# A change to a kernel

A Trainium2 kernel in raw Bass. Each change is traced through the code before it is run; then its result is given, and at the end why.

## The inputs

From the reference program:

~~~python
kernel_name = 'mk_prb_d1_jaxref_r4_3783dc'
_drawn_inputs = setup_inputs
def setup_inputs(seed: int=0):
    np.random.seed(seed)
    _w = jnp.asarray
    def _L0_attn_setup():
        import jax, jax.numpy as jnp
        import numpy as np
        DIM = 256
        H = 16
        HD = DIM // H
        BS = 64
        SPARSITY = 0.95
        SCALE = HD ** (-0.5)
        key = jax.random.key(seed)
        k1, k2, k3 = jax.random.split(key, 3)
        B, N = (2, 512)
        x = jax.random.normal(k1, (B, N, DIM), jnp.float32)
        qkv_w = jax.random.normal(k2, (3 * DIM, DIM), jnp.float32) * DIM ** (-0.5)
        proj_w = jax.random.normal(k3, (DIM, DIM), jnp.float32) * DIM ** (-0.5)
        proj_b = jnp.zeros((DIM,), jnp.float32)
        return {'x': x, 'qkv_w': qkv_w, 'proj_w': proj_w, 'proj_b': proj_b}
    _L0_attn_in = _L0_attn_setup()
    def _L0_ffn_setup():
        import jax, jax.numpy as jnp
        import numpy as np
        B, S, D = (2, 512, 256)
        E, K, F = (16, 2, 128)
        FS = 256
        key = jax.random.key(seed)
        ks = jax.random.split(key, 8)
        def w(k, shape, fan_in):
            return jax.random.normal(k, shape, jnp.float32) / np.sqrt(fan_in).astype(np.float32)
        return {'x': jax.random.normal(ks[0], (B, S, D), jnp.float32), 'Wr': w(ks[1], (D, E), D), 'Wg': w(ks[2], (E, D, F), D), 'Wu': w(ks[3], (E, D, F), D), 'Wd': w(ks[4], (E, F, D), F), 'Sg': w(ks[5], (D, FS), D), 'Su': w(ks[6], (D, FS), D), 'Sd': w(ks[7], (FS, D), FS)}
    _L0_ffn_in = _L0_ffn_setup()
    _d = {'L0_attn_x': _L0_attn_in['x'], 'L0_attn_qkv_w': _L0_attn_in['qkv_w'], 'L0_attn_proj_w': _L0_attn_in['proj_w'], 'L0_attn_proj_b': _L0_attn_in['proj_b'], 'L0_ffn_Wr': _L0_ffn_in['Wr'], 'L0_ffn_Wg': _L0_ffn_in['Wg'], 'L0_ffn_Wu': _L0_ffn_in['Wu'], 'L0_ffn_Wd': _L0_ffn_in['Wd'], 'L0_ffn_Sg': _L0_ffn_in['Sg'], 'L0_ffn_Su': _L0_ffn_in['Su'], 'L0_ffn_Sd': _L0_ffn_in['Sd']}
    _x0 = _d['L0_attn_x']
    _d['L0_attn_x'] = jax.random.normal(jax.random.fold_in(jax.random.key(seed), 1), (16, 512, 256), dtype=_x0.dtype)
    del _x0
    return _d
def setup_inputs(seed=0):
    import zlib
    import numpy as np
    out = dict(_drawn_inputs(seed))
    spreads = {'L0_attn_proj_b': (0.0, 0.1)}
    factors = {}
    for name, (base, spread) in spreads.items():
        noise = np.random.default_rng([zlib.crc32(name.encode()), seed]).standard_normal(out[name].shape)
        drawn = base * np.exp(spread * noise) if base else spread * noise
        out[name] = jnp.asarray(drawn.astype(out[name].dtype))
    for name, factor in factors.items():
        out[name] = (out[name] * factor).astype(out[name].dtype)
    return out
~~~

## The kernel

This version passes the check below. Parts that the changes do not touch are left out, as marked.

~~~python
from contextlib import ExitStack
import concourse.bass as bass
from concourse import mybir
ALU = mybir.AluOpType
ACT = mybir.ActivationFunctionType
AX = mybir.AxisListType.X
F32 = mybir.dt.float32
F32R = mybir.dt.float32r
I32 = mybir.dt.int32
P = 128
MASKED = -float(2 ** 100)
LN_EPS = 1e-5
class Order:
    def __init__(self, engine, sem, base=0):
        self.engine, self.sem, self.base, self.n = engine, sem, base, 0
# ... lines 16 to 20 left out
def f32(ap):
    return ap.bitcast(F32)
class Shapes:
    def __init__(self, x, qkv_wT, Wr, Wg, Sg):
        self.B, self.N, self.D = x.shape
        self.T = self.B * self.N
        self.KD = self.D // P
        self.TB = self.N // P
# ... lines 29 to 31 left out
        self.H, self.HD = 16, self.D // 16
        self.BS = 64
        self.M = self.N // self.BS
# ... lines 35 to 38 left out
def phase_route(nc, sh, dram, keep):
    B, N, D, KD, TB, NT, E = sh.B, sh.N, sh.D, sh.KD, sh.TB, sh.NT, sh.E
    ST, M = sh.SLOT_TILES, sh.M
    with ExitStack() as ctx:
        def sb(name, shape, dt=F32):
            return ctx.enter_context(nc.sbuf_tensor(name, shape, dt))
        def ps(name, shape=(P, 512)):
            return ctx.enter_context(nc.psum_tensor(name, list(shape), F32))
        def sem(name):
            return ctx.enter_context(nc.semaphore(name))
# ... lines 49 to 75 left out
        before = sb("before", [P, P])
# ... lines 77 to 85 left out
        exp_ready = sem("exp_ready")
# ... lines 87 to 109 left out
        def _(sp):
# ... lines 111 to 115 left out
            def step(b, i, load):
                ready, at, nxt = sp.snap(b + 1), sp.snap(b), sp.snap(b + 2)
# ... lines 118 to 129 left out
        def route_pairs(order):
# ... lines 131 to 152 left out
            v.tensor_tensor(r["pairs"][:].rearrange("p (e t) -> p t e", e=E), r["hot0"][:], r["hot1"][:],
                            ALU.add).then_inc(pairs_ready, 1)
# ... lines 155 to 169 left out
            do(v.scalar_tensor_tensor(out=r["base"][:], in0=r["begin"][:], scalar=float(P), in1=ahead[:, :, 0],
                                      op0=ALU.mult, op1=ALU.subtract))
# ... lines 172 to 181 left out
                do(v.tensor_reduce(r["slot"][:, j, :], r["cand"][:], AX, ALU.add))
            do(v.tensor_copy(keep["slot"][:], r["slot"][:]))
# ... lines 184 to 193 left out
            Q, G, W = ST // 2, sh.GATE_LAG, sh.DOWN_LAG
# ... lines 195 to 203 left out
        def _(pool):
# ... lines 205 to 220 left out
            nc.gpsimd.affine_select(out=keep["ident"][:], in_=keep["ident"][:], compare_op=ALU.not_equal, fill=1.0,
                                    base=0, pattern=[[-1, P]], channel_multiplier=1).then_inc(ident_made, 1)
            nc.gpsimd.affine_select(out=before[:], in_=before[:], compare_op=ALU.is_gt, fill=0.0,
                                    base=0, pattern=[[1, P]], channel_multiplier=-1).then_inc(ident_made, 1)
# ... lines 225 to 335 left out
                nc.tensor.matmul(ps_before[c][:], before[:], route["pairs"][:, cols], start=True, stop=True)
                last = nc.tensor.matmul(ps_all[c][:], ones[:], route["pairs"][:, cols], start=True, stop=True)
# ... lines 338 to 365 left out
def past(b, n):
    return not isinstance(b, int) or b >= n
# ... lines 368 to 381 left out
def phase_shared(nc, sh, dram, keep):
    B, N, D, KD, TB, NT, FS = sh.B, sh.N, sh.D, sh.KD, sh.TB, sh.NT, sh.FS
    M, BS, H, HD = sh.M, sh.BS, sh.H, sh.HD
    HG = P // HD
    KF = FS // P
    with ExitStack() as ctx:
        def sb(name, shape, dt=F32):
            return ctx.enter_context(nc.sbuf_tensor(name, shape, dt))
        def sem(name):
            return ctx.enter_context(nc.semaphore(name))
        def two(name, shape, dt=F32):
            return [sb(f"{name}{i}", shape, dt) for i in range(2)]
# ... lines 394 to 405 left out
        hh = [two(f"sh_hh{f}_", [P, N], F32R) for f in range(KF)]
        hl = [two(f"sh_hl{f}_", [P, N], F32R) for f in range(KF)]
        ps_gu = [[ctx.enter_context(nc.psum_tensor(f"sh_ps_gu{f}{g}", [P, N], F32)) for g in range(2)]
# ... lines 409 to 430 stand in the diff
        x_here = [sem(f"sh_x_here{i}") for i in range(2)]
# ... lines 432 to 449 left out
        def _(sp):
            for g, w in enumerate((dram["Sg"], dram["Su"])):
                sp.dma_start(w_in[:, :, g, :], w.rearrange("(k p) f -> p k f", p=P)).then_inc(w_here, 16)
            sp.dma_start(wd_in[:], dram["Sd"].rearrange("(k p) d -> p k d", p=P)).then_inc(w_here, 16)
            sp.dma_start(bias[:], dram["proj_b"].broadcast_to([P, D])).then_inc(w_here, 16)
            sp.dma_start(qkv_in[:], dram["qkv_wT"].rearrange("(k p) d -> p k d", p=P)[:, :, 0:2 * D]).then_inc(qkv_here, 16)
            for i in range(2):
                sp.dma_start(x_in[i][:], one(x_tok[i:i + 1])).then_inc(x_here[i], 16)
            def store_x(b, i):
                ready, at = (b + 1, b) if isinstance(b, int) else (sp.snap(b + 1), sp.snap(b))
                sp.wait_ge(xh_ready, ready)
                sp.wait_ge(xl_ready, ready)
# ... lines 462 to 472 stand in the diff
                sp.dma_start(one(part_tok[bass.ds(at, 1)]), part[i][:]).then_inc(part_stored[i], 16)
            def load(b, i):
                used, at = (b - 1, b) if isinstance(b, int) else (sp.snap(b - 1), sp.snap(b))
                sp.wait_ge(xb_ready, used)
                sp.dma_start(x_in[i][:], one(x_tok[bass.ds(at, 1)])).then_inc(x_here[i], 16)
# ... lines 478 to 482 left out
            with sp.Fori(2, B // 2) as h:
                for i in range(2):
# ... lines 485 to 512 stand in the diff
            def step(h, i):
                if past(h, 2):
                    pool.wait_ge(in_table[i], (h // 2 if isinstance(h, int) else h_half[0]) * (2 * G * 16))
                nc.gpsimd.tensor_copy(stage_place[i][:], keep["place"][:, :, bass.ds(h * G, G)]).then_inc(staged, 1)
                nc.gpsimd.tensor_copy(stage_token[i][:], keep["token"][:, bass.ds(h * G, G)]).then_inc(staged, 1)
# ... lines 518 to 532 left out
            for i in range(2):
                pool.wait_ge(in_table[i], (S // 2) * 2 * G * 16)
        @block.scalar
        def _(act):
            act.wait_ge(w_here, 64)
            nc.scalar.copy(w_part[0][:], w_in[:])
            nc.scalar.copy(wd_part[0][:], wd_in[:]).then_inc(w_high, 1)
            def high_x(b, i, before):
                if past(b, 2):
# ... lines 542 to 554 stand in the diff
                    act.wait_ge(gs_ready, KF * b - KF + f + 1)
                nc.scalar.activation(th[f][:], ps_gu[f][0][:], ACT.Tanh, scale=0.5).then_inc(tanh_ready, 1)
            def high_h(b, i, f):
# ... lines 558 to 560 left out
                nc.scalar.copy(hh[f][i][:], hid[f][:]).then_inc(hh_ready, 1)
            def step(b, hb, i):
                if not isinstance(b, int) or b < B - 1:
                    high_x(b + 1, 1 - i, hb + i)
                for f in range(KF):
# ... lines 566 to 573 stand in the diff
            with act.Fori(2, B // 2 - 1) as h:
                for i in range(2):
# ... lines 576 to 596 stand in the diff
                order = Order(dve, select_order)
                dve.wait_ge(c_in_psum, 1)
                order.done(nc.vector.tensor_reduce(c_top[:], ps_c[:], AX, ALU.max))
                order.wait()
                order.done(nc.vector.tensor_tensor(kept[:], ps_c[:], c_top[:].unsqueeze(2).broadcast_to([P, B, M]), ALU.is_ge))
# ... lines 602 to 608 stand in the diff
                    dve.wait_ge(gu_in_psum, KF * b - KF)
                    dve.wait_ge(x_stored[i], 32 * before)
                nc.vector.tensor_tensor(xl[i][:], keep["xT"][:, :, bass.ds(b * N, N)], f32(xh[i][:]),
                                        ALU.subtract).then_inc(xl_ready, 1)
            def hidden(b, f):
                dve.wait_ge(tanh_ready, KF * b + f + 1)
                nc.vector.scalar_tensor_tensor(out=gs[f][:], in0=th[f][:], scalar=1.0, in1=ps_gu[f][0][:],
                                               op0=ALU.add, op1=ALU.mult).then_inc(gs_ready, 1)
# ... lines 617 to 620 left out
                nc.vector.scalar_tensor_tensor(out=hid[f][:], in0=gs[f][:], scalar=0.5, in1=ps_gu[f][1][:],
                                               op0=ALU.mult, op1=ALU.mult).then_inc(hid_ready, 1)
# ... lines 623 to 625 left out
            def add_bias(b, hb, i):
                dve.wait_ge(x_here[i], 16 * hb + 16)
# ... lines 628 to 661 left out
        def _(pe):
# ... lines 663 to 669 left out
            def block_scores():
                pe.wait_ge(sums_ready, 1)
# ... lines 672 to 678 stand in the diff
            def gate_up(b, i):
# ... lines 680 to 708 left out
def phase_experts(nc, sh, dram, keep):
    D, KD, E, F, ST = sh.D, sh.KD, sh.E, sh.F, sh.SLOT_TILES
# ... lines 711 to 713 left out
    with ExitStack() as ctx:
        def sb(name, shape, dt=F32):
            return ctx.enter_context(nc.sbuf_tensor(f"ex_{name}", shape, dt))
        def ps(name, shape):
            return ctx.enter_context(nc.psum_tensor(f"ex_{name}", shape, F32))
        def sem(name):
            return ctx.enter_context(nc.semaphore(f"ex_{name}"))
# ... lines 721 to 757 left out
        def _(sp):
# ... lines 759 to 770 left out
            def step(p, i):
                i = i % 2
                at = p * (2 * P) if isinstance(p, int) else sp.snap(p * (2 * P))
                ready = p + 1 if isinstance(p, int) else sp.snap(p + 1)
# ... lines 775 to 795 left out
        def _(act):
# ... lines 797 to 824 left out
            half = [None]
# ... lines 826 to 874 left out
        def _(pe):
# ... lines 876 to 914 left out
            group = [None]
# ... lines 916 to 939 left out
def phase_attention(nc, sh, dram, keep):
    B, N, D, KD, TB, H, HD, M = sh.B, sh.N, sh.D, sh.KD, sh.TB, sh.H, sh.HD, sh.M
    G = 4
    Q = H // G
# ... lines 944 to 950 stand in the diff
    U = B * J
    WORK = ((1, "qk", 0), (2, "top", 0), (3, "qk", 1), (5, "o", 0), (7, "turn", 0), (9, "turn", 1), (10, "top", 1),
            (11, "qk", 2), (13, "o", 1), (15, "qk", 3), (17, "final", 0), (18, "top", 2), (19, "final", 1), (21, "o", 2),
            (23, "v", 0), (25, "v", 1), (26, "top", 3), (29, "o", 3))
    with ExitStack() as ctx:
        def sb(name, shape, dt=F32):
            return ctx.enter_context(nc.sbuf_tensor(f"at_{name}", shape, dt))
        def ps(name, shape):
            return ctx.enter_context(nc.psum_tensor(f"at_{name}", shape, F32))
        def sem(name):
            return ctx.enter_context(nc.semaphore(f"at_{name}"))
        ring = [ps(f"ring{i}", [P, 2, N]) for i in range(RING)]
        ps_pv = ps("ps_pv", [P, N])
        ps_work = ps("ps_work", [P, N])
        stack = [[sb(f"stack{s}{r}", [P, 4, N], F32R) for r in range(3)] for s in range(2)]
        pt = [sb(f"pt{t}", [P, G, N]) for t in range(TB)]
        w_part, wp_part = keep["qkv_part"], keep["proj_part"]
        vx = [sb(f"vx{i}", [P, TB, H, 2 * HD]) for i in range(3)]
        xh, xl = sb("xh", [P, KD, N], F32R), sb("xl", [P, KD, N], F32R)
# ... lines 970 to 976 stand in the diff
        on_raw = [sb(f"on_raw{c}", [P, N]) for c in range(KD)]
        on_part = [sb(f"on_part{x}", [P, KD, N], F32R) for x in range(2)]
        part = sb("part", [P, TB, D])
# ... lines 980 to 986 stand in the diff
            sem("qk_in_psum"), sem("raw_ready"), sem("split_high"), sem("split_ready"))
        qk_out = [sem(f"qk_out{g}") for g in range(KD)]
        stack_here = [sem(f"stack_here{g}") for g in range(KD)]
        s_in_psum, s_max = sem("s_in_psum"), sem("s_max")
        top_in_psum, top_high, top_low = sem("top_in_psum"), sem("top_high"), sem("top_low")
        top_here = [sem(f"top_here{i}") for i in range(2)]
        st_in_psum, exp_ready = sem("st_in_psum"), sem("exp_ready")
# ... lines 994 to 996 left out
        on_in_psum, turn_ready, on_high, on_low = sem("on_in_psum"), sem("turn_ready"), sem("on_high"), sem("on_low")
# ... lines 998 to 1003 stand in the diff
        one = lambda ap: ap.rearrange("o p t d -> (o p) t d")
# ... lines 1005 to 1017 left out
        def at(j, first, last):
# ... lines 1019 to 1023 left out
        def group(c, q):
            return (2 * c + q // 2) % 3
        @block.sync
        def _(sp):
            def val(x):
                return x if isinstance(x, int) else sp.snap(x)
            def load_x(b):
                here, used = val(b), val(2 * b)
                if past(b, 1):
                    sp.wait_ge(v_in_psum, used)
# ... lines 1034 to 1081 stand in the diff
                sp.dma_start(one(out_tok[bass.ds(here, 1)]), part[:]).then_inc(out_stored, 16)
            def load_part(b):
                here, stored = val(b), val(16 * b)
                if past(b, 1):
# ... lines 1086 to 1126 stand in the diff
        @block.gpsimd
# ... lines 1128 to 1133 stand in the diff
            for i in range(3):
                nc.gpsimd.memset(vx[i][:], 0.0).then_inc(ones_made, 1)
            pool.wait_ge(ones_made, 4)
# ... lines 1137 to 1149 stand in the diff
                                        ALU.subtract).then_inc(split_ready, 1)
            def split_on(b, c):
# ... lines 1152 to 1157 stand in the diff
                                        ALU.subtract).then_inc(on_low, 1)
            def gather_y(b):
                if past(b, 1):
                    pool.wait_ge(added, 4 * b)
                nc.gpsimd.tensor_copy(stage[:], keep["slot"][:, :, bass.ds(TB * b, TB)]).then_inc(staged, 1)
                pool.wait_ge(staged, 1)
# ... lines 1164 to 1169 stand in the diff
            def add_y(b):
                pool.wait_ge(y_here, 2 * TB * 16 * (b + 1))
                for j in range(2):
                    nc.gpsimd.tensor_tensor(
                        yg[j][:], yg[j][:],
                        keep["weight"][:, j, bass.ds(TB * b, TB)].unsqueeze(2).broadcast_to([P, TB, D]),
                        ALU.mult).then_inc(added, 1)
                pool.wait_ge(part_here, 16 * b + 16)
# ... lines 1178 to 1187 stand in the diff
                    split_on(b - 1, 0)
# ... lines 1189 to 1199 left out
        def _(act):
            def raw_qk(b, which):
                act.wait_ge(qk_in_psum, QK * b + which + 1)
                if past(b, 1) or which >= 2:
                    act.wait_ge(split_ready, QK * b + which - 1)
                nc.scalar.copy(qk_raw[which % 2][:], ps_work[:]).then_inc(raw_ready, 1)
            def take_v(b, c, o):
                act.wait_ge(v_in_psum, 2 * b + o + 1)
                nc.scalar.copy(vx[c][:, 2 * o:2 * o + 2, :, 0:HD],
                               ps_work[:].rearrange("p (t h d) -> p t h d", t=2, h=H)).then_inc(v_ready, 1)
            def raw_on(b, c):
# ... lines 1211 to 1213 left out
                nc.scalar.copy(on_raw[c][:], ps_work[:]).then_inc(turn_ready, 1)
            def take_pv(u):
# ... lines 1216 to 1218 left out
                nc.scalar.copy(o_unit[:], ps_pv[:]).then_inc(pv_ready, 1)
            def exp_pair(b, c, j):
                n, t, pair = J * b + j, j % HALF // 2, j % 2
                act.wait_ge(st_in_psum, n + 1)
                if pair == 0 and past(n, HALF):
# ... lines 1224 to 1230 stand in the diff
                take_v(0, 0, o)
            def body(b, c, first=False, last=False):
                for j in range(J):
# ... lines 1234 to 1249 left out
        def _(dve):
            v = nc.vector
            def max_pair(b, slot, m, u, k):
# ... lines 1253 to 1257 left out
                v.tensor_reduce(cols[:, :, TB * pair + t], slot[0][:], AX, ALU.max).then_inc(s_max, 1)
            def take_top(u, q, past_use):
                i = q % 2
# ... lines 1261 to 1269 stand in the diff
                dve.wait_ge(ot_in_psum, u + 1)
                o = ps_work[:].rearrange("p (t g c) -> p t g c", t=TB, g=G)
                if past(u, 1):
                    dve.wait_ge(on_ready, u)
                v.reciprocal(rec[:], o[:, :, :, HD]).then_inc(rec_ready, 1)
# ... lines 1275 to 1277 left out
                v.tensor_tensor(on[:, :, q * G * HD:(q + 1) * G * HD].rearrange("p t (g d) -> p t g d", g=G),
                                o[:, :, :, 0:HD], rec[:].unsqueeze(3).broadcast_to([P, TB, G, HD]),
                                ALU.mult).then_inc(on_ready, 1)
            def add_final(b, o):
                dve.wait_ge(added, 4 * (b + 1))
                dve.wait_ge(fin_in_psum, 2 * b + o + 1)
                rows = part[:, 2 * o:2 * o + 2, :].rearrange("p t d -> p (t d)")
                v.tensor_tensor(rows, ps_work[:], rows, ALU.add).then_inc(fin_ready, 1)
# ... lines 1286 to 1289 left out
            def body(b, c, first=False, last=False):
                for j in range(J):
                    q = j // HALF
                    if not (last and q >= 2):
                        max_pair(b, (s_slot(c, j), q % 2), J * b + j + 2 * HALF, Q * b + q + 2, j % HALF)
# ... lines 1295 to 1301 stand in the diff
                            take_o(b - 1, Q - 1)
# ... lines 1303 to 1309 left out
        def _(pe):
            def qk(b, which):
# ... lines 1312 to 1340 left out
            def top_by_query(u, q):
                pe.wait_ge(s_max, HALF * u + HALF)
                nc.tensor.transpose(ps_work[0:G * TB, 0:P], top[q % 2][:], keep["ident"][:]).then_inc(top_in_psum, 1)
# ... lines 1344 to 1348 left out
            def work_free(b, name, which):
                if name == "qk":
                    pe.wait_ge(raw_ready, QK * (b + 1) + which + 1)
                elif name == "v":
                    pe.wait_ge(v_ready, 2 * (b + 1) + which + 1)
                elif name == "top":
                    pe.wait_ge(top_low, Q * b + which + 2)
                elif name == "o":
                    pe.wait_ge(on_ready, Q * b + which)
# ... lines 1358 to 1360 left out
                    pe.wait_ge(fin_ready, 2 * b + (which - 1))
# ... lines 1362 to 1368 stand in the diff
                    last = nc.tensor.matmul(slot[:, half, :], stack[0][r][rows, pl, t * P:(t + 1) * P],
                                            stack[1][r][rows, pl, :], start=True, stop=True)
                last.then_inc(s_in_psum, 1)
# ... lines 1372 to 1378 stand in the diff
                    last = nc.tensor.matmul(slot[:, half, :], stack[1][r][rows, pl, t * P:(t + 1) * P],
                                            stack[0][r][rows, pl, :], start=True, stop=True)
                last.then_inc(st_in_psum, 1)
            def pv(b, c, q, t):
                u = Q * b + q
                pe.wait_ge(exp_ready, 2 * (TB * u + t + 1))
# ... lines 1385 to 1389 left out
                for g in range(G):
# ... lines 1391 to 1397 stand in the diff
                qk(0, which)
            for o in range(2):
                pe.wait_ge(*((v_ready, 1) if o else (raw_ready, QK)))
# ... lines 1401 to 1408 left out
            def body(b, c, first=False, last=False):
                for j in range(J):
                    q, n = j // HALF, J * b + j
                    ahead = not (last and q >= 2)
                    if isinstance(n, int) and n + 2 * HALF - 2 >= U:
                        pe.wait_ge(exp_ready, n - 2)
                    else:
                        pe.wait_ge(s_max, n + 2 * HALF - 1)
# ... lines 1417 to 1427 left out
                    for name, which in at(j, first, last):
                        earlier = [w for k, *w in WORK if present(*w, first, last)]
                        here = earlier.index([name, which])
# ... lines 1431 to 1450 left out
            pe.wait_ge(on_ready, Q * B - 1)
            o_by_token(Q * B - 1)
            for c in range(KD):
                pe.wait_ge(*((turn_ready, KD * (B - 1) + 1) if c else (on_ready, Q * B)))
# ... lines 1455 to 1458 left out
def build(nc, x, qkv_wT, proj_wT, proj_b, Wr, Wg, Wu, Wd, Sg, Su, Sd, out, phases=9):
    sh = Shapes(x, qkv_wT, Wr, Wg, Sg)
    dram = dict(x=x, qkv_wT=qkv_wT, proj_wT=proj_wT, proj_b=proj_b, Wr=Wr, Wg=Wg, Wu=Wu, Wd=Wd, Sg=Sg, Su=Su,
                Sd=Sd, out=out)
    def scratch(name, shape, dt=F32):
        dram[name] = nc.dram_tensor(f"scratch_{name}", list(shape), dt, kind="Internal").ap()
# ... lines 1465 to 1476 stand in the diff
        keep = dict(
            ident=sb("ident", [P, P]),
            slot=sb("slot", [P, 2, sh.NT], I32),
# ... lines 1480 to 1485 stand in the diff
            keep["xT"] = inner.enter_context(nc.sbuf_tensor("xT_all", [P, sh.KD, sh.T], F32))
            keep["xsum"] = inner.enter_context(nc.sbuf_tensor("xsum", [P, sh.KD, sh.B * sh.M], F32))
# ... lines 1488 to 1496 left out
def kernel(L0_attn_x, L0_attn_qkv_w, L0_attn_proj_w, L0_attn_proj_b, L0_ffn_Wr, L0_ffn_Wg, L0_ffn_Wu, L0_ffn_Wd,
           L0_ffn_Sg, L0_ffn_Su, L0_ffn_Sd):
# ... lines 1499 to 1505 stand in the diff
    nc = bacc.Bacc("TRN2", target_bir_lowering=False, num_devices=1)
    args = [nc.dram_tensor(n, a.shape, mybir.dt.from_np(a.dtype), kind="ExternalInput").ap()
# ... lines 1508 to 1511 left out
~~~

## The check

Each version is built for the chip and then run in the instruction-level simulator with its race detector on. The run must end, and the outputs must be finite and agree with the reference within bounds. A version can fail by a data race, a semaphore race, a deadlock, NaN or inf, wrong values, a read of memory that it has not written, or a refusal by the build. The simulator fills memory that was never written with NaN and refuses most reads of bytes that still belong to an earlier tile.

## Change 1, to the kernel above

~~~diff
--- before.py
+++ after.py
@@ -409,22 +409,20 @@
                  for f in range(KF)]
         ps_out = [ctx.enter_context(nc.psum_tensor(f"sh_ps_out{i}", [P, 2, D], F32)) for i in range(TB // 2)]
         qkv_in = sb("sh_qkv_in", [P, KD, 2 * D])
-        own_head = sb("sh_own_head", [P, HG])
+        own_all = sb("sh_own_all", [P, 2, 4, HD])
+        own_head = sb("sh_own_head", [P, 2, 4])
         eye_all = sb("sh_eye_all", [P, H, M])
         eye = sb("sh_eye", [P, M])
         k_sum = sb("sh_k_sum", [P, KD, B, M])
-        q_own = [sb(f"sh_q_own{g}", [P, B, HG, M]) for g in range(KD)]
+        q_own = [sb(f"sh_q_own{g}", [P, B, 2, M, 4]) for g in range(KD)]
         c_top = sb("sh_c_top", [P, B])
         kept = sb("sh_kept", [P, B, M])
         kept2 = sb("sh_kept2", [P, B, M])
-        mask = sb("sh_mask", [P, B, M])
-        wide = two("sh_wide", [P, M, BS])
         ps_sum = ctx.enter_context(nc.psum_tensor("sh_ps_sum", [P, 2, KD, B * M], F32))
         ps_c = ctx.enter_context(nc.psum_tensor("sh_ps_c", [P, B, M], F32))
         qkv_here, select_made, sums_in_psum = sem("sh_qkv_here"), sem("sh_select_made"), sem("sh_sums_in_psum")
+        own_made = sem("sh_own_made")
         sums_ready, c_in_psum, select_order = sem("sh_sums_ready"), sem("sh_c_in_psum"), sem("sh_select_order")
-        mask_ready, wide_ready = sem("sh_mask_ready"), sem("sh_wide_ready")
-        wide_stored = [sem(f"sh_wide_stored{i}") for i in range(2)]
         w_here = sem("sh_w_here")
         w_high = sem("sh_w_high")
         w_low = sem("sh_w_low")
@@ -462,11 +460,6 @@
                 for x, parts in enumerate((xh, xl)):
                     sp.dma_start(dram["xp"][bass.ds(at, 1), x].rearrange("o p k n -> (o p) k n"),
                                  f32(parts[i][:])).then_inc(x_stored[i], 16)
-            def store_wide(b, i):
-                ready, at = (b + 1, b) if isinstance(b, int) else (sp.snap(b + 1), sp.snap(b))
-                sp.wait_ge(wide_ready, ready)
-                sp.dma_start(dram["mask"][bass.ds(at, 1)].rearrange("o p n -> (o p) n"),
-                             wide[i][:].rearrange("p m c -> p (m c)")).then_inc(wide_stored[i], 16)
             def step(b, i):
                 ready, at = ((TB // 2) * (b + 1), b) if isinstance(b, int) else (sp.snap((b + 1) * (TB // 2)), sp.snap(b))
                 sp.wait_ge(part_ready, ready)
@@ -485,28 +478,22 @@
                     load(2 * h + i, i)
                     store_x(2 * h + i - 1, 1 - i)
                     step(2 * h + i - 2, i)
-                    store_wide(2 * h + i - 4, i)
             store_x(B - 1, 1)
             for b in range(B - 2, B):
                 step(b, b % 2)
-            for b in range(B - 4, B):
-                store_wide(b, b % 2)
             for i in range(2):
                 sp.wait_ge(part_stored[i], 16 * (B // 2))
                 sp.wait_ge(x_stored[i], 32 * (B // 2))
-                sp.wait_ge(wide_stored[i], 16 * (B // 2))
         @block.gpsimd
         def _(pool):
-            nc.gpsimd.memset(own_head[:], 1.0).then_inc(select_made, 1)
+            nc.gpsimd.memset(own_all[:], 1.0).then_inc(select_made, 1)
             nc.gpsimd.memset(eye_all[:], 1.0).then_inc(select_made, 1)
             pool.wait_ge(select_made, 2)
-            nc.gpsimd.affine_select(out=eye_all[:], in_=eye_all[:], compare_op=ALU.is_equal, fill=0.0, base=0,
-                                    pattern=[[-M, H], [-1, M]], channel_multiplier=1).then_inc(select_made, 1)
-            nc.gpsimd.affine_select(out=own_head[:], in_=own_head[:], compare_op=ALU.is_ge, fill=0.0, base=0,
-                                    pattern=[[-HD, HG]], channel_multiplier=1).then_inc(select_made, 1)
-            pool.wait_ge(select_made, 4)
-            nc.gpsimd.affine_select(out=own_head[:], in_=own_head[:], compare_op=ALU.is_gt, fill=0.0, base=HD,
-                                    pattern=[[HD, HG]], channel_multiplier=-1).then_inc(select_made, 1)
+            by_row = eye_all[:].rearrange("p (a r) m -> p a r m", r=4)
+            nc.gpsimd.affine_select(out=by_row, in_=by_row, compare_op=ALU.is_equal, fill=0.0, base=0,
+                                    pattern=[[-4 * M, H // 4], [-1, 4], [-4, M]], channel_multiplier=1).then_inc(select_made, 1)
+            nc.gpsimd.affine_select(out=own_all[:], in_=own_all[:], compare_op=ALU.is_equal, fill=0.0, base=0,
+                                    pattern=[[-4 * HD, 2], [-1, 4], [-4, HD]], channel_multiplier=1).then_inc(select_made, 1)
             G = 4
             stage_place = [sb(f"sh_stage_place{i}", [P, 2, G], I32) for i in range(2)]
             stage_token = [sb(f"sh_stage_token{i}", [P, G], I32) for i in range(2)]
@@ -542,13 +529,6 @@
                     act.wait_ge(gu_in_psum, KF * b - KF)
                     act.wait_ge(x_stored[i], 32 * before)
                 nc.scalar.copy(xh[i][:], keep["xT"][:, :, bass.ds(b * N, N)]).then_inc(xh_ready, 1)
-            def widen(b, hb, i):
-                if past(b, 2):
-                    act.wait_ge(wide_stored[i], 16 * hb)
-                else:
-                    act.wait_ge(mask_ready, 1)
-                nc.scalar.copy(wide[i][:], mask[:, bass.ds(b, 1), :].rearrange("p o m -> p (o m)").unsqueeze(2)
-                               .broadcast_to([P, M, BS])).then_inc(wide_ready, 1)
             def tanh(b, f):
                 act.wait_ge(gu_in_psum, KF * b + f + 1)
                 if past(b, 1):
@@ -566,8 +546,6 @@
                     tanh(b, f)
                 for f in range(KF):
                     high_h(b, i, f)
-                if past(b, 2):
-                    widen(b - 2, hb - 1, i)
             high_x(0, 0, 0)
             for b in range(4):
                 step(b, b // 2, b % 2)
@@ -576,21 +554,22 @@
                     step(2 * h + i, h, i)
             for b in range(B - 2, B):
                 step(b, b // 2, b % 2)
-            for b in range(B - 2, B):
-                widen(b, b // 2, b % 2)
         @block.vector
         def _(dve):
             dve.wait_ge(w_high, 1)
             nc.vector.tensor_tensor(w_part[1][:], w_in[:], f32(w_part[0][:]), ALU.subtract)
             nc.vector.tensor_tensor(wd_part[1][:], wd_in[:], f32(wd_part[0][:]), ALU.subtract).then_inc(w_low, 1)
             def block_means():
-                dve.wait_ge(select_made, 5)
+                dve.wait_ge(select_made, 4)
                 dve.wait_ge(sums_in_psum, 1)
                 nc.vector.tensor_copy(k_sum[:].rearrange("p k b m -> p k (b m)"), ps_sum[:, 1])
+                nc.vector.tensor_reduce(own_head[:], own_all[:], AX, ALU.max).then_inc(own_made, 1)
+                dve.wait_ge(own_made, 1)
                 for g in range(KD):
-                    last = nc.vector.tensor_tensor(
-                        q_own[g][:], ps_sum[:, 0, g].rearrange("p (b m) -> p b m", m=M).unsqueeze(2).broadcast_to([P, B, HG, M]),
-                        own_head[:].unsqueeze(1).unsqueeze(3).broadcast_to([P, B, HG, M]), ALU.mult)
+                    for e in range(2):
+                        last = nc.vector.tensor_tensor(
+                            q_own[g][:, :, e], ps_sum[:, 0, g].rearrange("p (b m) -> p b m", m=M).unsqueeze(3).broadcast_to([P, B, M, 4]),
+                            own_head[:, e].unsqueeze(1).unsqueeze(2).broadcast_to([P, B, M, 4]), ALU.mult)
                 last.then_inc(sums_ready, 1)
                 nc.vector.tensor_reduce(eye[:], eye_all[:].rearrange("p h m -> p m h"), AX, ALU.max)
             def select():
@@ -602,7 +581,7 @@
                 order.wait()
                 order.done(nc.vector.tensor_tensor(kept2[:], kept[:], eye[:].unsqueeze(1).broadcast_to([P, B, M]), ALU.max))
                 order.wait()
-                nc.vector.tensor_scalar(mask[:], kept2[:], -1.0, -MASKED, ALU.add, ALU.mult).then_inc(mask_ready, 1)
+                nc.vector.tensor_scalar(keep["mask"][:], kept2[:], -1.0, -MASKED, ALU.add, ALU.mult)
             def low_x(b, i, before):
                 dve.wait_ge(xh_ready, b + 1)
                 if past(b, 2):
@@ -672,7 +651,7 @@
                 for b in range(B):
                     for g in range(KD):
                         last = nc.tensor.matmul(ps_c[HG * M * g:HG * M * (g + 1), b, :],
-                                                q_own[g][:, b].rearrange("p h m -> p (h m)"), k_sum[:, g, b, :],
+                                                q_own[g][:, b].rearrange("p e m r -> p (e m r)"), k_sum[:, g, b, :],
                                                 start=True, stop=True)
                 last.then_inc(c_in_psum, 1)
             pe.wait_ge(w_low, 1)
@@ -944,7 +923,7 @@
     HALF = 2 * TB
     J = Q * HALF
     QK = 2 * KD
-    PAIRED, MASK0 = 2 * HD, 3 * HD
+    MASK0 = 3 * HD
     TOP0 = MASK0 + M
     ROWS = TOP0 + 2
     RING = 3
@@ -970,7 +949,7 @@
         qk_raw = [sb(f"qk_raw{s}", [P, N]) for s in range(2)]
         qk_part = [[sb(f"qk_part{s}{x}", [P, N], F32R) for x in range(2)] for s in range(2)]
         top = [sb(f"top{i}", [P, G * TB]) for i in range(2)]
-        top_part = [[sb(f"top_part{i}{x}", [G * TB, P], F32R) for x in range(2)] for i in range(2)]
+        top_part = [sb(f"top_part{i}", [G * TB, 2, P], F32R) for i in range(2)]
         o_unit = sb("o_unit", [P, N])
         rec = sb("rec", [P, TB, G])
         on = sb("on", [P, TB, D])
@@ -980,7 +959,9 @@
         yg = [sb(f"yg{j}", [P, TB, D]) for j in range(2)]
         stage = sb("stage", [P, 2, TB], I32)
         block_of = sb("block_of", [M, N])
-        minus = sb("minus", [2, N])
+        minus = sb("minus", [M, N])
+        zero = sb("zero", [M, N])
+        wide = sb("wide", [P, M, sh.BS])
         consts, ones_made, const_rows = sem("consts"), sem("ones_made"), sem("const_rows")
         x_here = sem("x_here")
         qk_in_psum, raw_ready, split_high, split_ready = (
@@ -998,6 +979,7 @@
         fin_in_psum, fin_ready = sem("fin_in_psum"), sem("fin_ready")
         staged, y_here, added = sem("staged"), sem("y_here"), sem("added")
         part_here, out_stored = sem("part_here"), sem("out_stored")
+        begun, widened, mask_out = sem("begun"), sem("widened"), sem("mask_out")
         tokens = lambda t: t.rearrange("(b t p) d -> b p t d", p=P, t=TB)
         part_tok = tokens(dram["part"])
         out_tok = dram["out"].rearrange("b (t p) d -> b p t d", p=P)
@@ -1034,48 +1016,43 @@
                 for x, into in enumerate((xh, xl)):
                     sp.dma_start(f32(into[:]), dram["xp"][bass.ds(here, 1), x].rearrange("o p k n -> (o p) k n")
                                  ).then_inc(x_here, 16)
-            def store_qk(b, which):
+            def slot(s, r, x):
+                return dram["stack"][s, r].rearrange("(e z) r n -> e (z r) n", e=2)[:, 4 * HD * x:4 * HD * (x + 1)]
+            def store_qk(b, c, which):
                 g, s = which // 2, which % 2
-                here, ready = val(b), val(QK * b + which + 1)
+                ready = val(QK * b + which + 1)
                 sp.wait_ge(split_ready, ready)
+                r = (2 * c + g) % 3
                 high, low = (f32(qk_part[s][x][:]) for x in range(2))
-                paired = lambda x: dram["qk"][bass.ds(here, 1), s, g, :, x, :].rearrange("o p n -> (o p) n")
-                sp.dma_start(paired(0), high).then_inc(qk_out[g], 16)
-                if s == 0:
-                    sp.dma_start(paired(1), low).then_inc(qk_out[g], 16)
-                else:
-                    sp.dma_start(paired(1), high).then_inc(qk_out[g], 16)
-                    sp.dma_start(dram["k_low"][bass.ds(here, 1), g].rearrange("o p n -> (o p) n"),
-                                 low).then_inc(qk_out[g], 16)
+                for x, rows in enumerate((high, high, low) if s else (high, low, high)):
+                    sp.dma_start(slot(s, r, x), rows).then_inc(qk_out[g], 16)
+            def store_mask(b, c):
+                ready = val(b + 1)
+                sp.wait_ge(widened, ready)
+                for g in range(KD):
+                    loaded = val(32 * b if g else 32 * b - 32)
+                    if past(b, 2 - g):
+                        sp.wait_ge(stack_here[1 - g], loaded)
+                    for e in range(2):
+                        rows = dram["stack"][1, (2 * c + g) % 3, 64 * e + MASK0:64 * e + TOP0].rearrange("m r n -> (m r) n")
+                        sp.dma_start(rows, wide[64 * g + 32 * e:64 * g + 32 * e + 32].rearrange("p m c -> p (m c)")
+                                     ).then_inc(mask_out, 16)
             def load_stack(b, c, g):
-                here, out = val(b), val(80 * b + 80)
+                out, masks = val(96 * b + 96), val(64 * b + 32 * g + 32)
                 if g == 1 and past(b, 1):
                     sp.wait_ge(st_in_psum, val(J * b - J // 2))
+                sp.wait_ge(mask_out, masks)
+                sp.wait_ge(qk_out[g], out)
                 r = (2 * c + g) % 3
-                for half in range(2):
-                    lo = 64 * half
-                    heads = dram["mask"][bass.ds(here, 1)].rearrange("o (r e m) n -> (o e) m r n", e=2, m=M)
-                    sp.dma_start(f32(stack[1][r][lo + MASK0:lo + TOP0, :, :]),
-                                 heads[half, :, 4 * g:4 * g + 4, :]).then_inc(stack_here[g], 16)
-                sp.wait_ge(qk_out[g], out)
-                for half in range(2):
-                    lo = 64 * half
-                    for s in range(2):
-                        both = dram["qk"][bass.ds(here, 1), s, g].rearrange("o (r e d) x n -> (o e) (d x) r n", e=2, d=HD)
-                        sp.dma_start(f32(stack[s][r][lo:lo + PAIRED, :, :]), both[half]).then_inc(stack_here[g], 16)
-                    third = dram["qk"][bass.ds(here, 1), 0, g, :, 0, :].rearrange("o (r e d) n -> (o e) d r n", e=2, d=HD)
-                    sp.dma_start(f32(stack[0][r][lo + PAIRED:lo + MASK0, :, :]), third[half]).then_inc(stack_here[g], 16)
-                    third = dram["k_low"][bass.ds(here, 1), g].rearrange("o (r e d) n -> (o e) d r n", e=2, d=HD)
-                    sp.dma_start(f32(stack[1][r][lo + PAIRED:lo + MASK0, :, :]), third[half]).then_inc(stack_here[g], 16)
+                for s in range(2):
+                    sp.dma_start(f32(stack[s][r][:]), dram["stack"][s, r]).then_inc(stack_here[g], 16)
             def top_rows(b, c, q):
                 ready = val(Q * b + q + 1)
                 sp.wait_ge(top_low, ready)
                 pairs = slice((q % 2) * 2, (q % 2) * 2 + 2)
-                for half in range(2):
-                    for x in range(2):
-                        row = 64 * half + TOP0 + x
-                        sp.dma_start(f32(stack[0][group(c, q)][row:row + 1, pairs, :]).rearrange("o r n -> o (r n)"),
-                                     f32(top_part[q % 2][x][half * HALF:(half + 1) * HALF, :])).then_inc(top_here[q % 2], 16)
+                for x in range(2):
+                    sp.dma_start(f32(stack[0][group(c, q)][TOP0 + x::64, pairs, :]).rearrange("e r n -> e (r n)"),
+                                 f32(top_part[q % 2][:, x, :])).then_inc(top_here[q % 2], 16)
             def store_out(b):
                 here, ready = val(b), val(2 * b + 2)
                 sp.wait_ge(fin_ready, ready)
@@ -1086,41 +1063,43 @@
                     sp.wait_ge(out_stored, stored)
                 sp.dma_start(part[:], one(part_tok[bass.ds(here, 1)])).then_inc(part_here, 16)
             load_x(0)
-            sp.wait_ge(consts, 4)
+            sp.wait_ge(consts, 5)
             for r in range(3):
-                for half in range(2):
-                    lo = 64 * half
-                    sp.dma_start(f32(stack[0][r][lo + MASK0:lo + TOP0, :, :]),
-                                 block_of[:].unsqueeze(1).broadcast_to([M, 4, N])).then_inc(const_rows, 16)
-                    sp.dma_start(f32(stack[1][r][lo + TOP0:lo + ROWS, :, :]),
-                                 minus[:].unsqueeze(1).broadcast_to([2, 4, N])).then_inc(const_rows, 16)
+                for e in range(2):
+                    for s, row, what in ((0, MASK0, block_of), (0, TOP0, zero), (1, TOP0, minus)):
+                        sp.dma_start(dram["stack"][s, r, 64 * e + row:64 * e + row + M],
+                                     what[:].unsqueeze(1).broadcast_to([M, 4, N])).then_inc(const_rows, 16)
+            store_mask(0, 0)
+            sp.wait_ge(const_rows, 16 * 18)
             for which in range(QK):
-                store_qk(0, which)
+                store_qk(0, 0, which)
                 if which % 2:
                     load_stack(0, 0, which // 2)
             load_part(0)
             top_rows(0, 0, 0)
             load_x(1)
             def body(b, c, first=False, last=False):
+                d = (c + 1) % 3
                 top_rows(b, c, 1)
                 if not last:
-                    store_qk(b + 1, 0)
-                    store_qk(b + 1, 1)
-                    load_stack(b + 1, (c + 1) % 3, 0)
+                    store_mask(b + 1, d)
+                    store_qk(b + 1, d, 0)
+                    store_qk(b + 1, d, 1)
+                    load_stack(b + 1, d, 0)
                 top_rows(b, c, 2)
                 if not last:
-                    store_qk(b + 1, 2)
-                    store_qk(b + 1, 3)
+                    store_qk(b + 1, d, 2)
+                    store_qk(b + 1, d, 3)
                 top_rows(b, c, 3)
                 if not last:
-                    load_stack(b + 1, (c + 1) % 3, 1)
+                    load_stack(b + 1, d, 1)
                 if not first:
                     store_out(b - 1)
                     load_part(b)
                 if not isinstance(b, int) or b + 2 < B:
                     load_x(b + 2)
                 if not last:
-                    top_rows(b + 1, (c + 1) % 3, 0)
+                    top_rows(b + 1, d, 0)
             batches(sp, body)
             store_out(B - 1)
             sp.wait_ge(out_stored, 16 * B)
@@ -1128,6 +1107,7 @@
         def _(pool):
             nc.gpsimd.memset(block_of[:], 1.0).then_inc(ones_made, 1)
             nc.gpsimd.memset(minus[:], -1.0).then_inc(consts, 1)
+            nc.gpsimd.memset(zero[:], 0.0).then_inc(consts, 1)
             pool.wait_ge(ones_made, 1)
             nc.gpsimd.affine_select(out=block_of[:], in_=block_of[:], compare_op=ALU.is_equal, fill=0.0, base=0,
                                     pattern=[[1, M], [0, sh.BS]], channel_multiplier=-1).then_inc(consts, 1)
@@ -1137,13 +1117,20 @@
             for i in range(3):
                 last = nc.gpsimd.memset(vx[i][:, :, :, HD:HD + 1], 1.0)
             last.then_inc(consts, 2)
+            def widen(b):
+                if past(b, 1):
+                    pool.wait_ge(mask_out, 64 * b)
+                    pool.sem_inc(begun, 1)
+                nc.gpsimd.tensor_copy(wide[:], keep["mask"][:, bass.ds(b, 1), :].rearrange("p o m -> p (o m)").unsqueeze(2)
+                                      .broadcast_to([P, M, sh.BS])).then_inc(widened, 1)
             def split(b, which):
                 s = which % 2
                 pool.wait_ge(raw_ready, QK * b + which + 1)
                 if which >= 2:
-                    pool.wait_ge(qk_out[0], 80 * b + 80)
+                    pool.wait_ge(qk_out[0], 96 * b + 96)
                 elif past(b, 1):
-                    pool.wait_ge(qk_out[1], 80 * b)
+                    pool.wait_ge(qk_out[1], 96 * b)
+                pool.sem_inc(begun, 1)
                 nc.gpsimd.tensor_copy(qk_part[s][0][:], qk_raw[s][:]).then_inc(split_high, 1)
                 pool.wait_ge(split_high, QK * b + which + 1)
                 nc.gpsimd.tensor_tensor(qk_part[s][1][:], qk_raw[s][:], f32(qk_part[s][0][:]),
@@ -1152,6 +1139,7 @@
                 pool.wait_ge(turn_ready, KD * b + c + 1)
                 if past(b, 1):
                     pool.wait_ge(fin_in_psum, 2 * b)
+                pool.sem_inc(begun, 1)
                 nc.gpsimd.tensor_copy(on_part[0][:, c, :], on_raw[c][:]).then_inc(on_high, 1)
                 pool.wait_ge(on_high, KD * b + c + 1)
                 nc.gpsimd.tensor_tensor(on_part[1][:, c, :], on_raw[c][:], f32(on_part[0][:, c, :]),
@@ -1164,6 +1152,8 @@
                 pool.sem_clear(staged)
                 for j in range(2):
                     for t in range(TB):
+                        pool.wait_ge(exp_ready, J * b + J // 2 + 2 * (TB * j + t))
+                        pool.sem_inc(begun, 1)
                         nc.gpsimd.indirect_dma_start(
                             out=yg[j][:, t, :], out_offset=None, in_=dram["y"],
                             in_offset=bass.IndirectOffsetOnAxis(ap=stage[:, j, t:t + 1], axis=0)).then_inc(y_here, 16)
@@ -1178,10 +1168,12 @@
                 for j in range(2):
                     pool.wait_ge(added, 4 * b + 2 + j)
                     nc.gpsimd.tensor_tensor(part[:], part[:], yg[j][:], ALU.add).then_inc(added, 1)
+            widen(0)
             for which in range(QK):
                 split(0, which)
             def body(b, c, first=False, last=False):
                 if not last:
+                    widen(b + 1)
                     split(b + 1, 0)
                     split(b + 1, 1)
                 if not first:
@@ -1224,7 +1216,7 @@
                     act.wait_ge(pv_in_psum, (J // 2) * b + j // 2 - TB + 1)
                 nc.scalar.activation(pt[t][:, 2 * pair:2 * pair + 2, :], st_slot(c, j)[:], ACT.Exp,
                                      scale=float(HD) ** -0.5).then_inc(exp_ready, 1)
-            act.wait_ge(consts, 4)
+            act.wait_ge(consts, 5)
             for which in range(QK):
                 raw_qk(0, which)
             for o in range(2):
@@ -1261,9 +1253,9 @@
                 dve.wait_ge(top_in_psum, u + 1)
                 if past_use is not None:
                     dve.wait_ge(top_here[i], past_use)
-                v.tensor_copy(top_part[i][0][:], ps_work[0:G * TB, 0:P]).then_inc(top_high, 1)
+                v.tensor_copy(top_part[i][:, 0, :], ps_work[0:G * TB, 0:P]).then_inc(top_high, 1)
                 dve.wait_ge(top_high, u + 1)
-                v.tensor_tensor(top_part[i][1][:], ps_work[0:G * TB, 0:P], f32(top_part[i][0][:]),
+                v.tensor_tensor(top_part[i][:, 1, :], ps_work[0:G * TB, 0:P], f32(top_part[i][:, 0, :]),
                                 ALU.subtract).then_inc(top_low, 1)
             def take_o(b, q):
                 u = Q * b + q
@@ -1295,7 +1287,7 @@
                     for name, which in at(j, first, last):
                         if name == "top":
                             uses = 2 * b + (which + 1) // 2
-                            take_top(Q * b + which + 1, (which + 1) % Q, 64 * uses if past(b, 1) or which >= 1 else None)
+                            take_top(Q * b + which + 1, (which + 1) % Q, 32 * uses if past(b, 1) or which >= 1 else None)
                         elif name == "o" and which:
                             take_o(b, which - 1)
                         elif name == "o":
@@ -1362,7 +1354,7 @@
             def s_pair(slot, b, c, q, k):
                 t, pair = k // 2, k % 2
                 if k == 0 and q % 2 == 0:
-                    pe.wait_ge(stack_here[q // 2], 160 * b + 160)
+                    pe.wait_ge(stack_here[q // 2], 32 * b + 32)
                 r, pl = group(c, q), (q % 2) * 2 + pair
                 for half in range(2):
                     rows = slice(64 * half, 64 * half + TOP0)
@@ -1372,7 +1364,7 @@
             def st_pair(slot, b, c, j):
                 q, t, pair = j // HALF, j % HALF // 2, j % 2
                 if j % HALF == 0:
-                    pe.wait_ge(top_here[q % 2], 128 * b + 64 * (q // 2) + 64)
+                    pe.wait_ge(top_here[q % 2], 64 * b + 32 * (q // 2) + 32)
                 r, pl = group(c, q), (q % 2) * 2 + pair
                 for half in range(2):
                     rows = slice(64 * half, 64 * half + ROWS)
@@ -1391,7 +1383,6 @@
                     last = nc.tensor.matmul(ps_pv[2 * HD * g:2 * HD * (g + 1), :], vx[c][:, t, G * q + g, :],
                                             pt[t][:, g, :], start=(t == 0), stop=(t == TB - 1))
                 last.then_inc(pv_in_psum, 1)
-            pe.wait_ge(const_rows, 16 * 12)
             for which in range(QK):
                 if which:
                     pe.wait_ge(raw_ready, which)
@@ -1465,12 +1456,10 @@
     slots = sh.SLOT_TILES * P
     scratch("xn", [sh.T, sh.D])
     scratch("xp", [sh.B, 2, P, sh.KD, sh.N])
-    scratch("mask", [sh.B, P, sh.N])
     scratch("part", [sh.T, sh.D])
     scratch("table", [slots, 1], I32)
     scratch("y", [slots, sh.D])
-    scratch("qk", [sh.B, 2, sh.KD, P, 2, sh.N])
-    scratch("k_low", [sh.B, sh.KD, P, sh.N])
+    scratch("stack", [2, 3, P, 4, sh.N])
     with ExitStack() as ctx:
         def sb(name, shape, dt=F32):
             return ctx.enter_context(nc.sbuf_tensor(name, shape, dt))
@@ -1480,6 +1469,7 @@
             place=sb("place", [P, 2, sh.NT], I32),
             token=sb("token", [P, sh.NT], I32),
             weight=sb("weight", [P, 2, sh.NT]),
+            mask=sb("mask", [P, sh.B, sh.M]),
             experts=sb("experts", [1, sh.SLOT_TILES // 2 + sh.DOWN_LAG], I32),
         )
         with ExitStack() as inner:
@@ -1499,7 +1489,11 @@
     import numpy as np
     import concourse.bacc as bacc
     from concourse.bass_utils import run_bass_kernel_spmd
-    arrays = dict(x=L0_attn_x, qkv_wT=np.asarray(L0_attn_qkv_w).T, proj_wT=np.asarray(L0_attn_proj_w).T,
+    def by_half(w):
+        three, half, d = w.shape[0] // 3, 2, w.shape[1]
+        rows = w[:2 * three].reshape(-1, 4, half, 16, d).transpose(0, 2, 3, 1, 4).reshape(2 * three, d)
+        return np.concatenate([rows, w[2 * three:]])
+    arrays = dict(x=L0_attn_x, qkv_wT=by_half(np.asarray(L0_attn_qkv_w)).T, proj_wT=np.asarray(L0_attn_proj_w).T,
                   proj_b=np.asarray(L0_attn_proj_b).reshape(1, -1), Wr=L0_ffn_Wr, Wg=L0_ffn_Wg, Wu=L0_ffn_Wu,
                   Wd=L0_ffn_Wd, Sg=L0_ffn_Sg, Su=L0_ffn_Su, Sd=L0_ffn_Sd)
     arrays = {f"in_{n}": np.ascontiguousarray(a) for n, a in arrays.items()}
~~~

### Trace

1. The hunks in order.
- Shared declarations: `own_all`, `own_head` [P,2,4] and `q_own` [P,B,2,M,4] are new or reshaped. `mask`, `wide` and their semaphores go, and `own_made` comes.
- Shared SP: `store_wide` and its waits go.
- Shared Pool: the selects change and `select_made` ends at 4.
- Shared ACT: `widen` goes.
- Shared DVE: `own_head` is a reduction, there are two products per g, and the result goes to `keep["mask"]`. PE gets a new operand view.
- Attention declarations: `top_part` merges x, `minus` becomes [8,N], and `zero`, `wide`, `begun`, `widened` and `mask_out` appear.
- Attention SP: q, k and mask go through `dram["stack"]` [2,3,P,4,N], with a ring of three slots. Counts on `qk_out`, `stack_here`, `top_here` and `const_rows` change.
- Attention Pool: `widen`, `sem_inc(begun)` and new `exp_ready` waits in `gather_y`.
- ACT, DVE and PE: constants are 5, 32 and 64, and the PE `const_rows` wait goes.
- Build: scratch tensors, `keep["mask"]`, and the row permutation `by_half`.

2. Sizes: B=16, N=512, KD=2, HD=16, M=8, TB=4, Q=4, HALF=8, J=32, QK=4, MASK0=48, TOP0=56, ROWS=58. `by_half` reshapes 512 rows to (z=4, r=4, e=2, 16) and transposes, so a row in a group of 128 is 64e+4d+r. The v rows are untouched. Head 2r+e of a group keeps its identity.

3. Does `own_head` match? The select keeps p-64e-r-4d=0, and the maximum over d gives 1 on exactly the channels of head (e,r). `own_made` orders the reduction before the products. The output `q_own[g][:, :, e]` is [P,16,8,4], and both inputs broadcast to that shape, one of them in PSUM. The PE view `(e m r)` has 64 contiguous columns into `ps_c[64g:64g+64]`. The row is 64g+32e+4m+r. `eye_all` keeps p-32a-r-4m=0, the same row, for a=2g+e. Pool waits for both memsets (2) before the selects, and DVE waits for 4. This closes.

4. Who orders `keep["mask"]` before its reader? `kept2` is waited on with `order.wait()`, and the write is in an earlier phase than `widen`. The phase boundary's own lines are left out. `keep["slot"]` crosses phases too, but that alone proves nothing. Nothing printed shows a fault. The buffer is in the outer `keep`, so later tensors do not alias it.

5. Is all of the DRAM stack written before `sp.dma_start(f32(stack[s][r][:]), dram["stack"][s, r])`? Per e, q/k pieces fill rows 0..47, since `4 * HD * x` slices of `(z r)` are 16 rows each. For s=0 rows 48..55 are `block_of` and 56..63 are `zero`. For s=1 rows 48..55 are masks and 56..63 are `minus`. No gap remains. The const DMAs number 3*2*3=18, and SP waits `16 * 18` before the first load. `consts` is 1+1+1+2=5, which matches both waits.

6. Values: s=0 pieces are (high, low, high) and s=1 pieces (high, high, low), which give hh+lh+hl. A piece [128,512] lands on [2,64,512] in flat order e,(d r), equal to 64e+4d+r. The old `top_rows` already paired [1,1024] with [8,128], so unequal shapes with equal counts were built. The mask source row 4m+r goes to destination `(m r)`. These agree.

7. `top_rows`: `TOP0 + x::64` selects rows 56+x and 120+x. It moves 2*1024 elements from 16 rows of 128. The load now also writes those rows, so can the load land after the top rows? `top_rows` waits `top_low`, which follows that unit's `s_max`, and `s_pair` had waited `stack_here[q // 2], 32 * b + 32`. The load is complete first. Two DMAs give 32 per use, and both 32*uses and 64b+32(q//2)+32 fit.

8. Reuse of the DRAM slots: group number n=2b+g uses slot n%3. For batch 1, g=0 takes fresh slot 2, while g=1 takes slot 0 after `stack_here[0]` reaches 32. For batch 2, g=0 takes slot 1 after `stack_here[1]` reaches 32, the load of batch 0. For batch 15 the values are 448 for g=0 and 480 for g=1. The later `store_qk` calls are behind these waits on SP. SBUF reuse for g=1 waits `st_in_psum` 32b-16. For g=0 the preceding `top_rows(b, c, 1)` depends on a PE transpose in body b, after all the st work of b-1. Closed.

9. `qk_out[g]` receives six DMAs, 96 per batch. `split` waits 96b+96 or 96b, always whole batches, and `load_stack` waits 96b+96. Every wait is a full count, so this closes.

10. `mask_out` is different. `store_mask` issues `.then_inc(mask_out, 16)` for g=0,e=0; g=0,e=1; g=1,e=0; g=1,e=1, which is 64 per batch on one semaphore. `load_stack` waits `masks` = 64b+32g+32. For batch 0 that is 32 for g=0 and 64 for g=1. Is 32 reached only by the two g=0 DMAs? At b=0 neither `past` test holds, so all four are issued with no completion wait between them. For b=1, `sp.wait_ge(stack_here[0], 32)` lies between the pairs, but it concerns the old stack load, not the first mask pair. So 96 at b=1, or 64*7+32=480 at b=7, can be met by increments of g=1 DMAs while a g=0 DMA is in flight.

11. Does something else order the g=0 mask writes before the g=0 load? The `const_rows` wait covers other DMAs. `qk_out[0]` covers the q/k DMAs. `split_ready` comes from Pool, which ran `widen(b)` earlier but waits for `mask_out` only before the next batch. Issue order on SP does not help: the Trainium skill's DMA page says completion is not FIFO per issuing engine, and that two DMAs in flight sharing one semaphore let a wait pass before the earlier one has landed. The load then reads rows 48..55 of `dram["stack"][1, r]` perhaps stale. The wait stays ambiguous on every batch. Here `stack_here[g]` and `qk_out[g]` are split by g, and `mask_out` is not.

12. `widen` waits `mask_out` 64b, which is a full count, so `wide` is safe. The g=1 load waits 64b+64, also full. Only the g=0 wait is partial.

13. Deadlock: `store_mask(b+1)` needs `widened` b+2, and Pool runs `widen(b + 1)` first in body b, needing stores from the previous body. `gather_y` waits at most 32b+30; for b=15 that is 510 of 512. Its place in the Pool body is left out, so nothing more can be claimed. `begun` is incremented only by Pool and never waited on.

14. Space: attention gains about 4.5 KiB (`zero`, `wide`, `mask`). The listed tensors come to about 185 KiB, below the usable 208 KiB.

15. Layout, counts and slot reuse hold. The fault is the g=0 wait on `mask_out`, first met in `load_stack(0, 0, 0)` at 32, where four unordered increments of 16 are available. The forecast is a report of a semaphore race. The data race on the mask rows is its consequence. A pass would need the checker to treat these DMAs as finishing in order.

Verdict before the run: it fails with a semaphore race (chance of passing: 20 in 100).

### Result

The version failed with a semaphore race.

~~~text
SemaphoreRace: SP (I-3240) waits for semaphore $220 at_mask_out >= 32, which can be met by SP (I-3226) (incremented it to 16), SP (I-3227) (incremented it to 32) and also by SP (I-3228) (incremented it to 48), SP (I-3229) (incremented it to 64): on hardware the wait may pass after either.
~~~

## Trying a fix

Steps 10 and 11 found this. In SP I-3240's wait for `at_mask_out` >= 32, I-3226 and I-3227 are the g=0 stores, I-3228 and I-3229 the g=1 stores. Each g needs its own count; widening must then await both groups.

~~~diff
--- before.py
+++ after.py
@@ -980,5 +980,6 @@
         staged, y_here, added = sem("staged"), sem("y_here"), sem("added")
         part_here, out_stored = sem("part_here"), sem("out_stored")
-        begun, widened, mask_out = sem("begun"), sem("widened"), sem("mask_out")
+        begun, widened = sem("begun"), sem("widened")
+        mask_out = [sem(f"mask_out{g}") for g in range(KD)]
         tokens = lambda t: t.rearrange("(b t p) d -> b p t d", p=P, t=TB)
         part_tok = tokens(dram["part"])
@@ -1037,10 +1038,10 @@
                         rows = dram["stack"][1, (2 * c + g) % 3, 64 * e + MASK0:64 * e + TOP0].rearrange("m r n -> (m r) n")
                         sp.dma_start(rows, wide[64 * g + 32 * e:64 * g + 32 * e + 32].rearrange("p m c -> p (m c)")
-                                     ).then_inc(mask_out, 16)
+                                     ).then_inc(mask_out[g], 16)
             def load_stack(b, c, g):
-                out, masks = val(96 * b + 96), val(64 * b + 32 * g + 32)
+                out, masks = val(96 * b + 96), val(32 * b + 32)
                 if g == 1 and past(b, 1):
                     sp.wait_ge(st_in_psum, val(J * b - J // 2))
-                sp.wait_ge(mask_out, masks)
+                sp.wait_ge(mask_out[g], masks)
                 sp.wait_ge(qk_out[g], out)
                 r = (2 * c + g) % 3
@@ -1120,5 +1121,6 @@
             def widen(b):
                 if past(b, 1):
-                    pool.wait_ge(mask_out, 64 * b)
+                    for g in range(KD):
+                        pool.wait_ge(mask_out[g], 32 * b)
                     pool.sem_inc(begun, 1)
                 nc.gpsimd.tensor_copy(wide[:], keep["mask"][:, bass.ds(b, 1), :].rearrange("p o m -> p (o m)").unsqueeze(2)
~~~

Each `mask_out[g]` gains 32 per batch, and `load_stack` waits for 32b+32, all that group has been given. SP issues the next batch's stores after that wait. Pool waits for 32b on both before rewriting `wide`, and later stores need the following `widened`. The patch costs one more semaphore. A second fault hidden by the first, perhaps in stack reuse, the phase boundary or left-out Pool order, is the larger risk; the printed counts close. Chance of passing: 85 in 100.

The patched version passed the check.

The run confirms that separate counts per g remove the reported race and that nothing else in the check fails; the patched version was not run on a chip. It cures the fault: both `load_stack` waits and the two waits in `widen` now ask for every increment issued on their semaphore so far. Nothing of the change is given up beyond one more semaphore, and the printed lines show no other place to mend. The hunks were run only together.

## Why change 1 failed

The deciding rule is in the Trainium skill's DMA page: a DMA runs on up to 16 engines that finish independently, so DMAs in flight on one semaphore can fill each other's count. Before the change the mask rows went to `dram["mask"]` in the shared phase, where SP waited at the end for the full `16 * (B // 2)` on each `wide_stored[i]`.

A chip could load mask rows of `dram["stack"]` before they land: unwritten bytes at batches 0 and 1, whose g=0 loads use the fresh slots 0 and 2, and stale ones from batch 2 on, after slot reuse. How often the rows would arrive late was not run.

The trace in hindsight. Steps 10 and 11 decided it, and the message bears them out. Step 4 rested on the unprinted phase boundary, and step 13 on the unprinted order of the Pool body. Step 14 gave only an approximate total. The pass of the patched version settles those doubts for the simulator: it keeps `keep["mask"]`, the `exp_ready` waits, the space use, the `stack` layout and the reuse of its three slots. Step 12 holds too, since the full-count wait in `widen` was only split by g.

To carry over. When DMAs for several groups are moved onto one semaphore and a consumer waits for only one group's share, add up every increment that can have arrived by that wait, those of earlier batches included. If the sum exceeds the waited value, each increment that the wait does not count must be ordered after the wait or after the increments that it counts; issue order gives neither, unless the waiting engine issues the uncounted DMA behind its wait.
